# A change to a kernel

A Trainium2 kernel in Tile for eight cores. Each change is traced through the code before it is run; then its result is given, and at the end why.

## The inputs

From the reference program:

~~~python
kernel_name = 'mk_prb_d1_jaxref_r8_249ffe'
~~~

The reference program's inputs, by name, type and shape, before any split over the cores:

~~~text
L0_attn_u: bfloat16 [2, 2048, 128]
L0_attn_in_proj_w: bfloat16 [642, 128]
L0_attn_conv_w: bfloat16 [384, 1, 4]
L0_attn_conv_b: bfloat16 [384]
L0_attn_dt_bias: bfloat16 [2]
L0_attn_A_log: bfloat16 [2]
L0_attn_D_param: bfloat16 [2]
L0_attn_norm_w: bfloat16 [256]
L0_attn_out_proj_w: bfloat16 [128, 256]
L0_ffn_gate_w: bfloat16 [8, 128]
L0_ffn_w1: bfloat16 [8, 341, 128]
L0_ffn_w2: bfloat16 [8, 341, 128]
L0_ffn_w3: bfloat16 [8, 128, 341]
~~~

## The kernel

This version passes the check below.

~~~python
import contextlib
import numpy as np
import concourse.bass as bass
from concourse import mybir
BF = mybir.dt.bfloat16
F32 = mybir.dt.float32
ACT = mybir.ActivationFunctionType
ALU = mybir.AluOpType
ALL = ("core_a", "core_b", "hbm")
GROUPS = [list(range(8))]
M3 = (113, 113, 115)
CAP = 64
BUFS = {"m": 1, "h": 4, "acc0": 1, "acc1": 1, "acc2": 1}
def input_shard_spec():
    return {
        "L0_ffn_w1": (ALL, None, None),
        "L0_ffn_w2": (ALL, None, None),
        "L0_ffn_w3": (ALL, None, None),
    }
def core_table():
    t = np.zeros((8, 128, 8), np.float32)
    for r in range(8):
        j = r % 4
        t[r, :, 0] = 1.0 if j > 0 else 0.0
        t[r, :, 1] = 1.0 if j > 0 else 0.0
        t[r, :, 2] = 1.0 if j > 1 else 0.0
        t[r, :, 3] = 1.0 if j > 2 else 0.0
        t[r, :, 4] = 1.0 - t[r, :, 2]
        t[r, :, 5] = 1.0 - t[r, :, 3]
    return t
def kernel(tc, ins, outs):
    nc = tc.nc
    pe, dve, act, pool, sp = nc.tensor, nc.vector, nc.scalar, nc.gpsimd, nc.sync
    u = ins["L0_attn_u"].rearrange("b l d -> (b l) d")
    ins = {k: (v[tuple(slice(None) for _ in v.shape)]) for k, v in ins.items()}
    win = ins["L0_attn_in_proj_w"]
    pid = nc.partition_id()
    table = nc.inline_tensor(core_table(), name="core_table")
    AP = bass.AP
    with (
        tc.sbuf_pool(name="sb", bufs=1) as sb,
        tc.sbuf_pool(name="rot", bufs=3) as rot,
        tc.psum_pool(name="ps", bufs=1) as ps,
        contextlib.ExitStack() as stack,
    ):
        walls = [sb.tile([128, 8, 2 * m + 128], BF, name=f"wall{j}") for j, m in enumerate(M3)]
        sall = sb.tile([128, 8, 130], BF, name="sall")
        bigs = [sb.tile([128, 8, 256], BF, name=f"big{h}") for h in range(2)]
        cc = stack.enter_context(tc.collective(replica_groups=GROUPS, shared_outs=[t[:] for t in (*walls, sall, *bigs)], sems=6))
        ET = mybir.EngineType
        stack.enter_context(tc.manual_schedule(engines={ET.Activation, ET.Pool, ET.PE, ET.DVE, ET.SP}))
        incs = []
        def send(k, dst, src):
            incs.append(cc.remote_dma_broadcast_einops(dst[:], src, remote_sem=cc.sems[k], repeat="R p f -> S p R f"))
        def arrived(k, dst):
            cc.wait_inc(cc.sems[k], incs[k], acquire=[dst[:]])
        def bank(name, tag="m"):
            return ps.tile([128, 512], F32, name=name, tag=tag, bufs=BUFS[tag])
        def bankb(name, tag="m"):
            return ps.tile([128, 1024], BF, name=name, tag=tag, bufs=BUFS[tag])
        def bcast_row(ap1d, n):
            return ap1d.unsqueeze(0).broadcast_to([128, n])
        alog = sb.tile([128, 2], BF, name="alog")
        act.dma_start(out=alog[:], in_=bcast_row(ins["L0_attn_A_log"], 2))
        wx = sb.tile([128, 3, 128], BF, name="wx")
        act.dma_start(out=wx[:], in_=win[256:640, :].rearrange("(p j) c -> p j c", j=3))
        us = sb.tile([128, 5, 128], BF, name="us")
        pool.memset(us[:, 4, :], 0.0)
        dg = sb.tile([10, 128], BF, name="dg")
        pool.dma_start(out=dg[2:10, :], in_=ins["L0_ffn_gate_w"][:, :])
        pool.dma_start(out=dg[0:2, :], in_=win[640:642, :])
        dtb = sb.tile([128, 2], BF, name="dtb")
        act.dma_start(out=dtb[:], in_=bcast_row(ins["L0_attn_dt_bias"], 2))
        onesb = sb.tile([128, 512], BF, name="onesb")
        dve.memset(onesb[:], 1.0)
        sp.dma_start(out=us[:, 0:4, :].rearrange("p (h j) c -> p h (j c)", h=2), in_=u[bass.ds(pid * 512, 512), :].rearrange("(h p j) c -> p h (j c)", h=2, j=2))
        sp.dma_start(out=us[0:3, 4, :], in_=u[bass.ds(((pid + 7) % 8) * 512 + 509, 3), :])
        wz = sb.tile([128, 2, 128], BF, name="wz")
        w1n = sb.tile([115, 3, 128], BF, name="w1n")
        w2n = sb.tile([115, 3, 128], BF, name="w2n")
        w3n = sb.tile([128, 341], BF, name="w3n")
        for dst, src in ((w1n, ins["L0_ffn_w1"]), (w2n, ins["L0_ffn_w2"])):
            win3 = AP(tensor=src.tensor, offset=src.offset, ap=[[128, 115], [113 * 128, 3], [1, 128]])
            sp.dma_start(out=dst[:], in_=win3)
        sp.dma_start(out=w3n[:], in_=ins["L0_ffn_w3"][0, :, :])
        tab = sb.tile([128, 8], F32, name="tab")
        sp.dma_start(out=tab[:], in_=table[bass.ds(pid, 1), :, :].rearrange("o p k -> p (o k)"))
        cw = sb.tile([128, 384, 4], BF, name="cw")
        sp.dma_start(out=cw[:].rearrange("p o k -> p (o k)"), in_=ins["L0_attn_conv_w"].rearrange("o a k -> (o a k)").unsqueeze(0).broadcast_to([128, 1536]))
        nw = sb.tile([128, 2], BF, name="nw")
        sp.dma_start(out=nw[:], in_=ins["L0_attn_norm_w"].rearrange("(h p) -> p h", p=128))
        dpar = sb.tile([128, 2], BF, name="dpar")
        sp.dma_start(out=dpar[:], in_=bcast_row(ins["L0_attn_D_param"], 2))
        wo = sb.tile([128, 256], BF, name="wo")
        sp.dma_start(out=wo[:], in_=ins["L0_attn_out_proj_w"][:, :])
        cbr = sb.tile([128, 384], BF, name="cbr")
        dve.memset(cbr[:], 0.0)
        sp.dma_start(out=cbr[0:1, :], in_=ins["L0_attn_conv_b"].unsqueeze(0))
        sp.dma_start(out=wz[:], in_=win[0:256, :].rearrange("(p j) c -> p j c", j=2))
        cbc = sb.tile([128, 1], BF, name="cbc")
        for h in range(2):
            sp.dma_start(out=cbc[h * 64:(h + 1) * 64, :], in_=ins["L0_attn_conv_b"][320:384].unsqueeze(1))
        onesf = sb.tile([128, 128], F32, name="onesf")
        dve.memset(onesf[:], 1.0)
        epst = sb.tile([128, 1], F32, name="epst")
        dve.memset(epst[:], 1e-5)
        identb = sb.tile([128, 128], BF, name="identb")
        pool.affine_select(out=identb[:], in_=onesb[:, 0:128], pattern=[[1, 128]], compare_op=ALU.is_equal, fill=0.0, base=0, channel_multiplier=-1)
        upf = sb.tile([128, 128], F32, name="upf")
        pool.affine_select(out=upf[:], in_=onesf[:], pattern=[[1, 128]], compare_op=ALU.is_ge, fill=0.0, base=0, channel_multiplier=-1)
        wss = [sb.tile([128, 2 * m + 128], BF, name=f"ws{j}") for j, m in enumerate(M3)]
        for j, m in enumerate(M3):
            pool.memset(wss[j][96:128, 2 * m:2 * m + 128], 0.0)
        upb = sb.tile([128, 128], BF, name="upb")
        pool.affine_select(out=upb[:], in_=onesb[:, 0:128], pattern=[[1, 128]], compare_op=ALU.is_ge, fill=0.0, base=0, channel_multiplier=-1)
        iob = sb.tile([128, 128, 8], BF, name="iob")
        pool.iota(iob[:], pattern=[[1, 128], [0, 8]], base=1, channel_multiplier=0, allow_small_or_imprecise_dtypes=True)
        iota = sb.tile([128, 8], F32, name="iota")
        pool.iota(iota[:], pattern=[[1, 8]], base=0, channel_multiplier=0, allow_small_or_imprecise_dtypes=True)
        def warmup(n, tag="acc0"):
            warm = bank("warm", tag)
            for _ in range(n):
                pe.matmul(warm[:], lhsT=onesb[:, 0:128], rhs=onesb[:], start=True, stop=True)
        warmup(7)
        aneg = sb.tile([128, 2], F32, name="aneg")
        act.activation(out=aneg[:], in_=alog[:], func=ACT.Exp)
        wxT = sb.tile([128, 384], BF, name="wxT")
        wT = sb.tile([128, 4, 384], BF, name="wT")
        pwx = bankb("pwx", "h")
        ptd = bankb("ptd", "acc1")
        dgT = sb.tile([128, 10], BF, name="dgT")
        ptu = bankb("ptu")
        for i in range(4):
            pe.transpose(ptu[:, i * 128:(i + 1) * 128], us[:, i, :], identb[:])
        for j in range(3):
            pe.transpose(pwx[:, j * 128:(j + 1) * 128], wx[:, j, :], identb[:])
        uT = sb.tile([128, 512], BF, name="uT")
        unused = sb.tile([128, 1], F32, name="unused")
        act.activation(out=unused[:], in_=epst[:], func=ACT.Sqrt)
        dve.tensor_scalar(out=aneg[:], in0=aneg[:], scalar1=-1.0, scalar2=None, op0=ALU.mult)
        st6 = sb.tile([128, 5, 6], F32, name="st6")
        mv = sb.tile([128, 5, 2], F32, name="mv")
        for i in range(5):
            dve.bn_stats(st6[:, i, :], us[:, i, :])
        for i in range(5):
            dve.bn_aggr(mv[:, i, :], st6[:, i, :])
        rstd = sb.tile([128, 5], F32, name="rstd")
        pe.transpose(ptd[:, 0:10], dg[:, :], identb[0:10, 0:10])
        act.copy(uT[:], ptu[:, 0:512])
        act.copy(dgT[:], ptd[:, 0:10])
        act.activation(out=rstd[:], in_=mv[:, :, 1], func=ACT.Sqrt, bias=epst[:])
        act.activation(out=unused[:], in_=epst[:], func=ACT.Softplus)
        act.copy(wxT[:].rearrange("c (p j) -> c j p", j=3), pwx[:, 0:384].rearrange("c (j p) -> c j p", j=3))
        ptf = {}
        def expert_T(j):
            m = M3[j]
            pt = ptf[j] = ps.tile([128, 384], BF, name=f"ptf{j}", tag=("m", "h", "acc0")[j], bufs=BUFS[("m", "h", "acc0")[j]])
            pe.transpose(pt[:, 0:m], w1n[0:m, j, :], identb[0:m, 0:m])
            pe.transpose(pt[:, 128:128 + m], w2n[0:m, j, :], identb[0:m, 0:m])
            pe.transpose(pt[0:m, 256:384], w3n[:, j * 113:j * 113 + m], identb[:])
        def expert_copy(j):
            m, pt = M3[j], ptf[j]
            src = pt[:, 0:256].rearrange("p (a b) -> p a b", a=2)[:, :, 0:m]
            copy = (act.copy, act.copy, dve.tensor_copy)[j]
            copy(wss[j][:, 0:2 * m].rearrange("p (a b) -> p a b", a=2), src)
            copy(wss[j][0:m, 2 * m:2 * m + 128], pt[0:m, 256:384])
        dve.reciprocal(out=rstd[:], in_=rstd[:])
        pg = bank("pg", "acc1")
        pgv = pg[:, 0:40].rearrange("p (i e) -> p i e", i=4)
        for i in range(4):
            pe.matmul(pgv[:, i, :], lhsT=uT[:, i * 128:(i + 1) * 128], rhs=dgT[:], start=True, stop=True)
        pe.matmul(pg[:, 40:50], lhsT=onesb[:, 0:128], rhs=dgT[:], start=True, stop=True)
        lg = sb.tile([128, 4, 10], F32, name="lg")
        dve.tensor_tensor(out=lg[:], in0=pg[:, 40:50].unsqueeze(1).broadcast_to([128, 4, 10]), in1=mv[:, 0:4, 0].unsqueeze(2).broadcast_to([128, 4, 10]), op=ALU.mult)
        dve.tensor_tensor(out=lg[:], in0=pgv, in1=lg[:], op=ALU.subtract)
        dve.tensor_tensor(out=lg[:], in0=lg[:], in1=rstd[:, 0:4].unsqueeze(2).broadcast_to([128, 4, 10]), op=ALU.mult)
        dtl = sb.tile([128, 2, 4], F32, name="dtl")
        dve.tensor_tensor(out=dtl[:], in0=lg[:, :, 0:2].rearrange("p i h -> p h i"), in1=dtb[:].unsqueeze(2).broadcast_to([128, 2, 4]), op=ALU.add)
        dt = sb.tile([128, 2, 4], F32, name="dt")
        act.activation(out=dt[:], in_=dtl[:], func=ACT.Softplus)
        expert_T(0)
        expert_T(1)
        expert_T(2)
        expert_copy(0)
        expert_copy(1)
        act.activation(out=unused[:], in_=epst[:], func=ACT.Exp)
        dve.tensor_tensor(out=rstd[:, 4:5], in0=rstd[:, 4:5], in1=tab[:, 0:1], op=ALU.mult)
        xn = sb.tile([128, 5, 128], BF, name="xn")
        def normed(*chunks):
            for i in chunks:
                dve.tensor_scalar(out=xn[:, i, :], in0=us[:, i, :], scalar1=mv[:, i, 0:1], scalar2=rstd[:, i:i + 1], op0=ALU.subtract, op1=ALU.mult)
        normed(4, 0, 1)
        dtA = sb.tile([128, 2, 4], F32, name="dtA")
        dve.tensor_tensor(out=dtA[:], in0=dt[:], in1=aneg[:].unsqueeze(2).broadcast_to([128, 2, 4]), op=ALU.mult)
        dA = sb.tile([128, 2, 2, 4], BF, name="dA")
        dve.tensor_copy(dA[:, 0], dtA[:])
        dve.tensor_tensor(out=dA[:, 1], in0=dtA[:], in1=dA[:, 0], op=ALU.subtract)
        normed(2, 3)
        warmup(4, "acc2")
        pcum = bank("pcum", "acc1")
        for k in range(2):
            pe.matmul(pcum[:, 0:8], lhsT=upb[:], rhs=dA[:, k].rearrange("p h i -> p (h i)"), start=(k == 0), stop=(k == 1))
        cum = sb.tile([128, 2, 4], F32, name="cum")
        dve.tensor_copy(cum[:], pcum[:, 0:8].rearrange("p (h i) -> p h i", h=2))
        nw16 = sb.tile([128, 2], F32, name="nw16")
        pool.tensor_scalar(out=nw16[:], in0=nw[:], scalar1=16.0, scalar2=None, op0=ALU.mult)
        for k in range(4):
            pool.tensor_tensor(out=wT[:, k, :], in0=wxT[:], in1=cw[:, :, k], op=ALU.mult)
            if k in (1, 2):
                send(k - 1, walls[k - 1], wss[k - 1][:])
        prs = [bank("pr"), bank("pr", "h")]
        def rows(h):
            for i in range(4):
                for k in range(2):
                    pe.matmul(prs[h][:, i * 128:(i + 1) * 128], lhsT=dA[:, k, h, i:i + 1].broadcast_to([128, 128]), rhs=upb[:], start=(k == 0), stop=(k == 1))
        rows(0)
        ptx = bankb("ptx", "acc2")
        pe.transpose(ptx[:, 512:516], xn[0:4, 4, :], identb[0:4, 0:4])
        for i in range(4):
            pe.transpose(ptx[:, i * 128:(i + 1) * 128], xn[:, i, :], identb[:])
        rows(1)
        xT = sb.tile([128, 516], BF, name="xT")
        expert_copy(2)
        send(2, walls[2], wss[2][:])
        cbf = sb.tile([128, 1], F32, name="cbf")
        pool.tensor_copy(cbf[:], cbc[:])
        c2w = sb.tile([128, 4, 2, 64], BF, name="c2w")
        for a in range(2):
            pool.tensor_copy(c2w[:, :, a, :], wT[:, :, 320:384])
        DM = sb.tile([128, 2, 4, 128], BF, name="DM")
        for h in range(2):
            pool.tensor_tensor(out=DM[:, h], in0=upf[:].unsqueeze(1).broadcast_to([128, 4, 128]), in1=dt[:, h, :].unsqueeze(2).broadcast_to([128, 4, 128]), op=ALU.mult)
        act.copy(xT[:, 1:4], ptx[:, 512:515])
        for h in range(2):
            act.copy(xT[:, 4 + h * 256:260 + h * 256].rearrange("c (p j) -> c j p", j=2), ptx[:, h * 256:(h + 1) * 256].rearrange("c (j p) -> c j p", j=2))
        L = sb.tile([128, 2, 4, 128], BF, name="L")
        Ld = sb.tile([128, 2, 4, 128], BF, name="Ld")
        Ec = sb.tile([128, 4, 128], F32, name="Ec")
        def decay(h):
            prv = prs[h][:].rearrange("p (i t) -> p i t", i=4)
            ag = rot.tile([128, 4, 128], F32, name="ag", tag="ag", bufs=2)
            dve.tensor_tensor(out=ag[:], in0=prv, in1=cum[:, h, :].unsqueeze(2).broadcast_to([128, 4, 128]), op=ALU.subtract)
            act.activation(out=Ec[h * 64:(h + 1) * 64], in_=prv[h * 64:(h + 1) * 64], func=ACT.Exp)
            act.activation(out=L[:, h], in_=ag[:], func=ACT.Exp)
        decay(0)
        wzT = sb.tile([128, 256], BF, name="wzT")
        woT = sb.tile([128, 2, 128], BF, name="woT")
        pxs = {}
        def taps(*ks):
            for k in ks:
                for i in range(4):
                    if i not in pxs:
                        pxs[i] = bank("px", "h" if i < 3 else "acc0")
                    if k < 0:
                        pe.matmul(pxs[i][:, 0:320], lhsT=onesb[:, 0:128], rhs=cbr[:, 0:320], start=True, stop=False)
                    else:
                        pe.matmul(pxs[i][:, 0:320], lhsT=xT[:, i * 128 + k + 1:i * 128 + k + 129], rhs=wT[:, k, 0:320], start=False, stop=(k == 3))
        m8 = sb.tile([128, 4, 8], F32, name="m8")
        for i in range(4):
            dve.max(out=m8[:, i, :], in_=lg[:, i, 2:10])
        ed = sb.tile([128, 4], F32, name="ed")
        dve.tensor_tensor(out=ed[:], in0=m8[:, :, 1], in1=m8[:, :, 0], op=ALU.subtract)
        ix = sb.tile([128, 4, 8], mybir.dt.uint32, name="ix")
        for i in range(4):
            dve.max_index(out=ix[:, i, :], in_max=m8[:, i, :], in_values=lg[:, i, 2:10])
        mask = sb.tile([128, 32], BF, name="mask")
        pm = sb.tile([128, 4, 8], BF, name="pm")
        ovi = sb.tile([1, 1], mybir.dt.int32, name="ovi")
        def positions():
            pos = bank("pos", "acc1")
            pe.matmul(pos[:, 0:32], lhsT=upb[:], rhs=mask[:], start=True, stop=True)
            pe.matmul(pos[:, 32:64], lhsT=onesb[:, 0:128], rhs=mask[:], start=True, stop=True)
            dve.tensor_tensor(out=pm[:].rearrange("p i e -> p (i e)"), in0=pos[:, 0:32], in1=mask[:], op=ALU.mult)
            dve.tensor_reduce(out=ovi[:], in_=pos[0:1, 32:64], axis=mybir.AxisListType.X, op=ALU.max)
        P = [sb.tile([128, 2, CAP, 8], BF, name=f"P{h}") for h in range(2)]
        Pw = [sb.tile([128, 2, CAP, 8], BF, name=f"Pw{h}") for h in range(2)]
        PT = [sb.tile([128, 8, 128], BF, name=f"PT{h}") for h in range(2)]
        PTs = sb.tile([128, 8, 128], BF, name="PTs")
        xg = [sb.tile([128, 2, 512], BF, name=f"xg{h}") for h in range(2)]
        def select(hf, base=0):
            for jj in range(2):
                dve.tensor_tensor(out=P[hf][:, jj], in0=iob[:, base:base + CAP, :], in1=pm[:, 2 * hf + jj, :].unsqueeze(1).broadcast_to([128, CAP, 8]), op=ALU.is_equal)
        def gather(hf, g, copy, tag="m"):
            px = bank("pgx", tag)
            pv = px[:].rearrange("c (e j s) -> c e j s", e=4, j=2)
            for jj in range(2):
                pe.matmul(pv[:, :, jj, :], lhsT=xn[:, 2 * hf + jj, :], rhs=P[hf][:, jj, :, 4 * g:4 * g + 4].rearrange("p s e -> p e s"), start=True, stop=True)
            copy(xg[hf][:, g, :], px[:])
        def weigh(hf, eng):
            for jj in range(2):
                eng.tensor_tensor(out=Pw[hf][:, jj], in0=P[hf][:, jj], in1=route[:, 2 * hf + jj, :].unsqueeze(1).broadcast_to([128, CAP, 8]), op=ALU.mult)
        def turn(hf, tag="h", dst=None):
            dst = PT[hf] if dst is None else dst
            pt = bankb("ptp", tag)
            for e in range(8):
                pe.transpose(pt[:, e * 128:(e + 1) * 128], Pw[hf][:, :, :, e].rearrange("p j s -> p (j s)"), identb[:])
            act.copy(dst[:].rearrange("p e t -> p (e t)"), pt[:])
        decay(1)
        taps(-1, 0)
        ixf = sb.tile([128, 4, 2], F32, name="ixf")
        dve.tensor_copy(ixf[:], ix[:, :, 0:2])
        oh = sb.tile([128, 2, 4, 8], F32, name="oh")
        for k in range(2):
            dve.tensor_tensor(out=oh[:, k], in0=iota[:].unsqueeze(1).broadcast_to([128, 4, 8]), in1=ixf[:, :, k].unsqueeze(2).broadcast_to([128, 4, 8]), op=ALU.is_equal)
        dve.tensor_tensor(out=mask[:].rearrange("p (i e) -> p i e", i=4), in0=oh[:, 0], in1=oh[:, 1], op=ALU.add)
        taps(1)
        positions()
        taps(2)
        select(0)
        act.activation(out=ed[:], in_=ed[:], func=ACT.Exp)
        act.activation(out=unused[:], in_=epst[:], func=ACT.Silu)
        for h in range(2):
            dve.tensor_scalar(out=L[:, h], in0=L[:, h], scalar1=1.0, scalar2=None, op0=ALU.min)
            pool.tensor_tensor(out=Ld[:, h], in0=L[:, h], in1=DM[:, h], op=ALU.mult)
        taps(3)
        gather(0, 0, dve.tensor_copy)
        gather(0, 1, dve.tensor_copy, "h")
        ptz = bankb("ptz", "acc1")
        for h in range(2):
            pe.transpose(ptz[:, 256 + h * 128:384 + h * 128], wo[:, h * 128:(h + 1) * 128], identb[:])
        for j in range(2):
            pe.transpose(ptz[:, j * 128:(j + 1) * 128], wz[:, j, :], identb[:])
        for j in range(3):
            arrived(j, walls[j])
        xB = sb.tile([128, 4, 320], BF, name="xB")
        for i in range(4):
            act.activation(out=xB[:, i, :], in_=pxs[i][:, 0:320], func=ACT.Silu)
        C2 = sb.tile([128, 512], BF, name="C2")
        def conv_c():
            pc = bank("pc", "acc2")
            for k in range(4):
                pe.matmul(pc[:], lhsT=c2w[:, k].rearrange("p a b -> p (a b)"), rhs=xT[:, k + 1:k + 513], start=(k == 0), stop=(k == 3))
            act.activation(out=C2[:], in_=pc[:], func=ACT.Silu, bias=cbf[:])
        sz = sb.tile([128, 2, 512], BF, name="sz")
        def gate_z(h, tag="m"):
            pz = bank("pz", tag)
            pe.matmul(pz[:], lhsT=wzT[:, h * 128:(h + 1) * 128], rhs=xT[:, 4:516], start=True, stop=True)
            act.activation(out=sz[:, h, :], in_=pz[:], func=ACT.Silu)
        units = [(hf, g, j) for hf in range(2) for g in range(2) for j in range(3)]
        youts = [ps.tile([128, 2, 128], F32, name=f"yout{jj}", tag=f"acc{jj + 1}", bufs=1) for jj in range(2)]
        live = {}
        ys = {}
        def first(n, tag="h"):
            hf, g, j = units[n]
            m, wv = M3[j], walls[j]
            p1 = bank("p1", tag)
            for e in range(4):
                pe.matmul(p1[0:m, e * 128:(e + 1) * 128], lhsT=wv[:, 4 * g + e, 0:m], rhs=xg[hf][:, g, e * 128:(e + 1) * 128], start=True, stop=True)
            s1 = rot.tile([128, 512], BF, name="s1", tag="s1" + tag, bufs=BUFS[tag] + 2)
            act.activation(out=s1[0:m, :], in_=p1[0:m, :], func=ACT.Silu)
            live[n] = s1
        def second(n, tag="h"):
            hf, g, j = units[n]
            m, wv = M3[j], walls[j]
            p2 = bank("p2", tag)
            for e in range(4):
                pe.matmul(p2[0:m, e * 128:(e + 1) * 128], lhsT=wv[:, 4 * g + e, m:2 * m], rhs=xg[hf][:, g, e * 128:(e + 1) * 128], start=True, stop=True)
            a = rot.tile([128, 512], BF, name="a", tag="a" + tag, bufs=BUFS[tag])
            dve.tensor_tensor(out=a[0:m, :], in0=live[n][0:m, :], in1=p2[0:m, :], op=ALU.mult)
            live[n] = a
        def third(n, tag="acc0"):
            hf, g, j = units[n]
            m, wv = M3[j], walls[j]
            if j == 0:
                ys[hf, g] = bank("y", tag)
            y, a = ys[hf, g], live.pop(n)
            for e in range(4):
                pe.matmul(y[:, e * 128:(e + 1) * 128], lhsT=a[0:m, e * 128:(e + 1) * 128], rhs=wv[0:m, 4 * g + e, 2 * m:2 * m + 128],
                          start=(j == 0 and e == 0), stop=(j == 2), skip_group_check=True)
        def keep(hf, g, copy, tag="ysb", bufs=4):
            ysb = rot.tile([128, 512], BF, name="ysb", tag=tag, bufs=bufs)
            copy(ysb[:], ys[hf, g][:])
            ys[hf, g] = ysb
        def add_input():
            for hf in range(2):
                for jj in range(2):
                    pe.matmul(youts[jj][:, hf, :], lhsT=identb[:], rhs=us[:, 2 * hf + jj, :], start=(hf == 0), stop=False, skip_group_check=True)
        def combine(hf, g, src=None):
            ysb = ys.pop((hf, g))
            src = PT[hf] if src is None else src
            for e in range(4):
                for jj in range(2):
                    r = slice(jj * 64, (jj + 1) * 64)
                    pe.matmul(youts[jj][:, hf, :], lhsT=src[r, 4 * g + e, :], rhs=ysb[r, e * 128:(e + 1) * 128],
                              start=False, stop=True, skip_group_check=True)
        def spill(hf):
            select(hf, CAP)
            weigh(hf, pool)
            turn(hf, "m", PTs)
            for g in range(2):
                gather(hf, g, act.copy)
                for j in range(3):
                    n = units.index((hf, g, j))
                    first(n, "m")
                    second(n, "m")
                    third(n, "h")
                keep(hf, g, act.copy, "ysm", 1)
                combine(hf, g, PTs)
        o = outs[0].rearrange("b l d -> (b l) d").rearrange("(r h p j) c -> h p r (j c)", r=8, h=2, j=2)
        def finish_half(hf):
            res = sb.tile([128, 2, 128], BF, name=f"res{hf}")
            for jj in range(2):
                i = 2 * hf + jj
                dve.scalar_tensor_tensor(out=res[:, jj, :], in0=pms[:, i * 128:(i + 1) * 128], scalar=rr[:, i:i + 1], in1=youts[jj][:, hf, :], op0=ALU.mult, op1=ALU.add)
            send(4 + hf, bigs[hf], res[:].rearrange("p j c -> p (j c)"))
        def store_half(hf):
            arrived(4 + hf, bigs[hf])
            for q in range(2):
                sp.dma_start(out=o[hf][:, 4 * q:4 * q + 4, :], in_=bigs[hf][:, 4 * q:4 * q + 4, :])
        BT = sb.tile([64, 512], BF, name="BT")
        Bw = sb.tile([128, 4, 2, 64], BF, name="Bw")
        Mt = sb.tile([128, 2, 4, 128], BF, name="Mt")
        R = sb.tile([128, 3, 128], F32, name="R")
        pay = sb.tile([128, 130], BF, name="pay")
        pp = sb.tile([128, 4], F32, name="pp")
        S4 = sb.tile([128, 512], F32, name="S4")
        G = sb.tile([128, 4, 128], BF, name="G")
        st = sb.tile([128, 4, 128], BF, name="st")
        CE = sb.tile([128, 512], BF, name="CE")
        sel = sb.tile([128, 3, 128], BF, name="sel")
        selD = sb.tile([128, 3, 2], BF, name="selD")
        cf = sb.tile([128, 2], F32, name="cf")
        sin = sb.tile([128, 128], F32, name="sin")
        yg = sb.tile([128, 2, 512], BF, name="yg")
        sq = sb.tile([128, 2, 512], BF, name="sq")
        rr = sb.tile([128, 4], F32, name="rr")
        rsx = sb.tile([128, 4], F32, name="rsx")
        rsg = sb.tile([128, 4], mybir.dt.int32, name="rsg")
        rst = sb.tile([128, 4], F32, name="rst")
        pms = sb.tile([128, 512], F32, name="pms")
        held = {}
        def bt():
            ptb = bankb("ptb", "h")
            for i in range(4):
                pe.transpose(ptb[0:64, i * 128:(i + 1) * 128], xB[:, i, 256:320], identb[:])
            act.copy(BT[:], ptb[0:64, 0:512])
        def weighted_b():
            w127 = sb.tile([128, 2, 4], BF, name="w127")
            dve.tensor_tensor(out=w127[:], in0=L[:, :, :, 127], in1=dt[:], op=ALU.mult)
            for h in range(2):
                dve.tensor_tensor(out=Bw[:, :, h, :], in0=xB[:, :, 256:320], in1=w127[:, h, :].unsqueeze(2).broadcast_to([128, 4, 64]), op=ALU.mult)
        def decays():
            dve.memset(pp[:, 0:1], 1.0)
            dve.tensor_copy(pp[:, 1:2], Ec[:, 0, 127:128])
            for i in range(1, 3):
                dve.tensor_tensor(out=pp[:, i + 1:i + 2], in0=pp[:, i:i + 1], in1=Ec[:, i, 127:128], op=ALU.mult)
            dve.tensor_tensor(out=pay[:, 128:130].bitcast(F32), in0=pp[:, 3:4], in1=Ec[:, 3, 127:128], op=ALU.mult)
        def state_products():
            psS = bank("psS")
            for i in range(4):
                for h in range(2):
                    pe.matmul(psS[h * 64:(h + 1) * 64, i * 128:(i + 1) * 128], lhsT=Bw[:, i, h, :], rhs=xB[:, i, h * 128:(h + 1) * 128], start=True, stop=True)
            act.copy(S4[:], psS[:])
        def states():
            for i in range(1, 4):
                dst = R[:, i, :] if i < 3 else pay[:, 0:128]
                src = R[:, i - 1, :] if i > 1 else S4[:, 0:128]
                dve.scalar_tensor_tensor(out=dst, in0=src, scalar=Ec[:, i, 127:128], in1=S4[:, i * 128:(i + 1) * 128], op0=ALU.mult, op1=ALU.add)
            send(3, sall, pay[:])
        def scaled_c():
            pool.tensor_tensor(out=CE[:], in0=C2[:], in1=Ec[:].rearrange("p i t -> p (i t)"), op=ALU.mult)
        def gram():
            pgm = bank("pgm", "h")
            for i in range(4):
                pe.matmul(pgm[:, i * 128:(i + 1) * 128], lhsT=BT[:, i * 128:(i + 1) * 128], rhs=C2[0:64, i * 128:(i + 1) * 128], start=True, stop=True)
            act.copy(G[:].rearrange("p i t -> p (i t)"), pgm[:])
        def mix(h):
            dve.tensor_tensor(out=Mt[:, h], in0=Ld[:, h], in1=G[:], op=ALU.mult)
            pool.tensor_tensor(out=Mt[:, h], in0=Mt[:, h], in1=DI[:, h, :].unsqueeze(1).broadcast_to([128, 4, 128]), op=ALU.add)
        def carry():
            mine = bass.ds((pid // 4) * 4, 3)
            dve.tensor_copy(selD[:], sall[:, mine, 128:130])
            dve.tensor_tensor(out=sel[:], in0=sall[:, mine, 0:128], in1=tab[:, 1:4].unsqueeze(2).broadcast_to([128, 3, 128]), op=ALU.mult)
            dve.tensor_tensor(out=cf[:], in0=selD[:].bitcast(F32)[:, 1:3, 0], in1=tab[:, 2:4], op=ALU.mult)
            dve.tensor_tensor(out=cf[:], in0=cf[:], in1=tab[:, 4:6], op=ALU.add)
            dve.scalar_tensor_tensor(out=sin[:], in0=sel[:, 0, :], scalar=cf[:, 0:1], in1=sel[:, 1, :], op0=ALU.mult, op1=ALU.add)
        def carry_states():
            dve.scalar_tensor_tensor(out=st[:, 0, :], in0=sin[:], scalar=cf[:, 1:2], in1=sel[:, 2, :], op0=ALU.mult, op1=ALU.add)
            for i in range(1, 4):
                dve.scalar_tensor_tensor(out=st[:, i, :], in0=st[:, 0, :], scalar=pp[:, i:i + 1], in1=(R[:, i - 1, :] if i > 1 else S4[:, 0:128]), op0=ALU.mult, op1=ALU.add)
        def local_outputs(h):
            py = held[h] = bank("py", ("m", "h")[h])
            hs = slice(h * 64, (h + 1) * 64)
            for i in range(4):
                pe.matmul(py[:, i * 128:(i + 1) * 128], lhsT=xB[:, i, h * 128:(h + 1) * 128], rhs=Mt[:, h, i, :], start=(i == 0), stop=False, skip_group_check=True)
        def carried_outputs(h):
            hs = slice(h * 64, (h + 1) * 64)
            for i in range(4):
                pe.matmul(held[h][:, i * 128:(i + 1) * 128], lhsT=st[hs, i, :], rhs=CE[hs, i * 128:(i + 1) * 128], start=False, stop=True, skip_group_check=True)
            dve.tensor_tensor(out=yg[:, h, :], in0=held[h][:], in1=sz[:, h, :], op=ALU.mult)
        def squares(h):
            pool.tensor_tensor(out=sq[:, h, :], in0=yg[:, h, :], in1=yg[:, h, :], op=ALU.mult)
        def square_sums():
            pss = held["pss"] = bank("pss", "h")
            sqv = sq[:].rearrange("p h (q t j) -> p h q j t", q=2, j=2)
            for i in range(4):
                for h in range(2):
                    pe.matmul(pss[:, i:i + 1], lhsT=sqv[:, h, i // 2, i % 2, :], rhs=onesb[:, 0:1], start=(h == 0), stop=(h == 1))
            dve.tensor_scalar(out=rsx[:], in0=pss[:, 0:4], scalar1=256e-5, scalar2=None, op0=ALU.add)
            dve.tensor_scalar(out=rsg[:], in0=rsx[:].bitcast(mybir.dt.int32), scalar1=1, scalar2=None, op0=ALU.logical_shift_right)
            dve.tensor_scalar(out=rr[:].bitcast(mybir.dt.int32), in0=rsg[:], scalar1=-1.0, scalar2=float(0x5F3759DF), op0=ALU.mult, op1=ALU.add)
        def newton():
            for _ in range(2):
                pool.tensor_tensor(out=rst[:], in0=rr[:], in1=rr[:], op=ALU.mult)
                pool.tensor_tensor(out=rst[:], in0=rst[:], in1=rsx[:], op=ALU.mult)
                pool.tensor_scalar(out=rst[:], in0=rst[:], scalar1=-0.5, scalar2=1.5, op0=ALU.mult, op1=ALU.add)
                pool.tensor_tensor(out=rr[:], in0=rr[:], in1=rst[:], op=ALU.mult)
        def project():
            pm = held["pm"] = bank("pm")
            ygv = yg[:].rearrange("p h (q t j) -> p h q j t", q=2, j=2)
            for i in range(4):
                for h in range(2):
                    pe.matmul(pm[:, i * 128:(i + 1) * 128], lhsT=ygv[:, h, i // 2, i % 2, :], rhs=woT[:, h, :], start=(h == 0), stop=(h == 1))
            act.copy(pms[:], pm[:])
        tw = sb.tile([128, 2, 4], F32, name="tw")
        route = sb.tile([128, 4, 8], BF, name="route")
        def routes():
            dve.tensor_scalar(out=tw[:, 1], in0=ed[:], scalar1=1.0, scalar2=None, op0=ALU.add)
            dve.reciprocal(out=tw[:, 0], in_=tw[:, 1])
            dve.tensor_tensor(out=tw[:, 1], in0=ed[:], in1=tw[:, 0], op=ALU.mult)
            for k in range(2):
                dve.tensor_tensor(out=oh[:, k], in0=oh[:, k], in1=tw[:, k].unsqueeze(2).broadcast_to([128, 4, 8]), op=ALU.mult)
            dve.tensor_tensor(out=route[:], in0=oh[:, 0], in1=oh[:, 1], op=ALU.add)
        DI = sb.tile([128, 2, 128], BF, name="DI")
        for h in range(2):
            pool.tensor_tensor(out=DI[:, h, :], in0=identb[:], in1=dpar[:, h:h + 1].broadcast_to([128, 128]), op=ALU.mult)
        def out_weights():
            for h in range(2):
                act.activation(out=woT[:, h, :], in_=ptz[:, 256 + h * 128:384 + h * 128], func=ACT.Copy, scale=nw16[:, h:h + 1])
        conv_c()
        first(0)
        weighted_b()
        bt()
        routes()
        weigh(0, pool)
        state_products()
        first(1)
        decays()
        scaled_c()
        second(0)
        first(2)
        gram()
        states()
        select(1)
        second(1)
        act.copy(wzT[:].rearrange("c (p j) -> c j p", j=2), ptz[:, 0:256].rearrange("c (j p) -> c j p", j=2))
        first(3)
        out_weights()
        mix(0)
        arrived(3, sall)
        plan = {
            0: [lambda: mix(1), lambda: gather(1, 0, act.copy, "h"), lambda: gate_z(0)],
            1: [carry, lambda: gate_z(1, "h"), lambda: weigh(1, pool)],
            2: [carry_states, lambda: keep(0, 0, act.copy), lambda: gather(1, 1, act.copy)],
            3: [lambda: turn(0, "m"), add_input],
            4: [lambda: local_outputs(0), lambda: carried_outputs(0), lambda: local_outputs(1), lambda: carried_outputs(1)],
            5: [lambda: squares(0), lambda: combine(0, 0), lambda: keep(0, 1, act.copy), lambda: squares(1)],
            6: [square_sums, newton, project],
            7: [lambda: combine(0, 1)],
            8: [lambda: keep(1, 0, act.copy)],
            11: [lambda: keep(1, 1, act.copy)],
        }
        before = {6: [lambda: turn(1)]}
        for n in range(12):
            if n + 4 < 12:
                first(n + 4)
            if n + 2 < 12:
                second(n + 2)
            for f in before.get(n, ()):
                f()
            third(n)
            for f in plan.get(n, ()):
                f()
            if n == 5:
                over = nc.values_load(ovi[0:1, 0:1], engines=(ET.Activation, ET.Pool, ET.PE, ET.DVE), min_val=0, max_val=128)
            if n == 9:
                with tc.If(over > CAP, preferred_fallthrough_block=False):
                    spill(0)
                combine(1, 0)
                finish_half(0)
        last = ys.pop((1, 1))
        with tc.If(over > CAP, preferred_fallthrough_block=False):
            spill(1)
        ys[1, 1] = last
        combine(1, 1)
        finish_half(1)
        for hf in range(2):
            store_half(hf)
~~~

## The check

Each version is built for the chip and then run in the instruction-level simulator with its race detector on. The run must end, and the outputs must be finite and agree with the reference within bounds. A version can fail by a data race, a semaphore race, a deadlock, NaN or inf, wrong values, a read of memory that it has not written, or a refusal by the build. The simulator fills memory that was never written with NaN and refuses most reads of bytes that still belong to an earlier tile. Tile gives a tile its slot at its first write; tiles of one tag take their slots in the order in which the code first writes them, while other ready work may be reordered; a deadlock over slots is found when the kernel is built.

## Change 1, to the kernel above

~~~diff
--- before.py
+++ after.py
@@ -386,14 +386,14 @@
         def spill(hf):
             select(hf, CAP)
             weigh(hf, pool)
-            turn(hf, "m", PTs)
+            turn(hf, "h", PTs)
             for g in range(2):
-                gather(hf, g, act.copy)
+                gather(hf, g, act.copy, "h")
                 for j in range(3):
                     n = units.index((hf, g, j))
-                    first(n, "m")
-                    second(n, "m")
-                    third(n, "h")
+                    first(n)
+                    second(n)
+                    third(n)
                 keep(hf, g, act.copy, "ysm", 1)
                 combine(hf, g, PTs)
         o = outs[0].rearrange("b l d -> (b l) d").rearrange("(r h p j) c -> h p r (j c)", r=8, h=2, j=2)
@@ -568,7 +568,7 @@
                 second(n + 2)
             for f in before.get(n, ()):
                 f()
-            third(n)
+            third(n, "m" if n == 9 else "acc0")
             for f in plan.get(n, ()):
                 f()
             if n == 5:
@@ -578,11 +578,9 @@
                     spill(0)
                 combine(1, 0)
                 finish_half(0)
-        last = ys.pop((1, 1))
+        combine(1, 1)
         with tc.If(over > CAP, preferred_fallthrough_block=False):
             spill(1)
-        ys[1, 1] = last
-        combine(1, 1)
         finish_half(1)
         for hf in range(2):
             store_half(hf)
~~~

### Trace

1. The diff, in order.
 - `spill`: `turn(hf, "m", PTs)` becomes `"h"`. The gather moves from tag m to h. `first` and `second` move from m to h, which also moves their rot tiles from `s1m`/`am` to `s1h`/`ah`. `third` moves from h to acc0.
 - Main loop: at n = 9 only, `third` gets tag "m", so the bank y for (hf, g) = (1, 1) moves from acc0 to m.
 - Tail: `combine(1, 1)` moves ahead of the second `If`, and the save and restore through `last` goes.
 - No semaphore, send or access pattern changes. PSUM bank counts (m 1, h 4, acc0 to acc2 1 each) stay the same.

2. Which units are affected? `units` has 12 entries, and index 9 is (1, 1, 0). `third` takes a bank only under `if j == 0`, at n = 0, 3, 6 and 9. So the tag at n = 10 and 11 is ignored, and those trips accumulate into `ys[1, 1]`, now in m. `keep(1, 1, act.copy)` at n = 11 reads it.

3. Is the m bank free at n = 9? Its users, in order: `gate_z(0)` at n = 0, `gather(1, 1, act.copy)` at n = 2, `turn(0, "m")` at n = 3, `local_outputs(0)` at n = 4 with its last read in `carried_outputs(0)`, and `project` at n = 6. `project` ends with `act.copy(pms[:], pm[:])`, the last access to that tile. `finish_half` reads `pms`, not `pm`. Trips 7 and 8 take no m bank. So y(1, 1) waits only for that copy, issued three trips earlier. Nothing else asks for m before or after the keep at n = 11, since `spill` no longer uses m. Closed.

4. Is acc0 free for the spill? y(1, 0) is taken at n = 6 and read out by `keep(1, 0, act.copy)` at n = 8. The `If` stands at n = 9, and y(1, 1) is no longer in acc0. Inside `spill(0)`, g = 0 takes acc0 at j = 0, and j = 1 and 2 accumulate. `keep(hf, g, act.copy, "ysm", 1)` reads it, and g = 1 then takes the bank again. With y(1, 1) left in acc0 the spill's `third` would have waited for a keep that comes after the block; the move to m removes that cycle. Closed by `"m" if n == 9`.

5. Are four h banks enough inside the spill? At n = 9 the last main-loop p1 is from `first(11)` at n = 7, and the last p2 is from `second(11)` at n = 9, ahead of the `If`. Both have their reader in the same function. `pss`, `py` of h = 1 and `ptp` of `turn(1)` were last read by n = 6. In the spill, `turn` ends in `act.copy(dst...)`, `gather` in `copy(xg...)`, `first` in the Silu and `second` in the multiply. Each bank is released by an instruction emitted before the next group. h holds nothing across the block.

6. The rot tiles need more care. `s1h` has 4 + 2 = 6 slots. s1(11) is read by `second(11)` before the block, so none is held. `ah` has 4 slots. `third(9)` has popped a(9), but a(10) and a(11) wait for `third(10)` and `third(11)`, which come after the `If`. The spill makes six `a` tiles. Can they get slots?
 - Before the block: a(8) and a(9) released, a(10) and a(11) held, so two slots are free.
 - Spill unit 0 takes one, and `third(0)` releases it. Unit 1 takes one, and `third(1)` releases it.
 - Unit 2 needs a third allocation. Slots come from a free pool, so it takes one that unit 0 or 1 gave back. At most one spill `a` is live at a time in program order, so two free slots suffice.
 - A strict ring would instead hand unit 2 the slot of a(10), whose reader stands behind the block, and the build would find a cycle. The scheduler's allocation is described as from the free pool, so this reading does not hold. It is the thinnest place in the change.

7. Do Python keys collide? `spill(0)` uses `live[0..5]`, all popped by n = 5, and leaves `live[10]` and `live[11]` alone. It writes `ys[0, 0]` and `ys[0, 1]`, popped by the combines at n = 5 and 7, and its own `combine` pops them again. `ys[1, 1]` is untouched in `spill(0)`, so `third(10)` finds the m bank.

8. The tail: `combine(1, 1)` pops the SBUF copy kept at n = 11. `spill(1)` then sets `ys[1, 0]` and `ys[1, 1]` afresh at j = 0 and pops both. The removed `last` lines protected a value that is now consumed beforehand. `combine(1, 1)` reads `PT[1]`, which `spill` does not write, because `turn` is given `PTs`. `finish_half(1)` still follows all of it.

9. Does the reordered sum change values? `combine` uses `start=False` into `youts`, and `add_input` opened each bank with `start=(hf == 0)`. The Trainium skill's PSUM page says a matmul without `first_mm` adds where the bit is set. No `first_mm` falls into acc1 or acc2 between the two places, so either order adds the same terms, apart from rounding.

10. Accumulation flags in the moved banks: y(1, 1) starts with `start=(j == 0 and e == 0)`. Per the same page that clears the whole 2 KiB bank on all quadrants written. The output has 128 partitions, so e = 1 to 3 overwrite and j = 1 and 2 add. The spill's own start falls in acc0, another bank, so it cannot clear bits of the open group in m.

11. Overwritten SBUF: `spill(0)` rewrites `P[0]`, `Pw[0]` and `xg[0]`, whose main readers ended with unit 5 and `turn(0)`. `spill(1)` rewrites `xg[1]` after `second(11)`. Tile tracks these accesses. Operands keep their shapes: ptp is BF [128, 1024] and the others F32 [128, 512], each 2 KiB, one bank. PE writes PSUM; ACT and DVE read it. No Pool instruction gains a PSUM operand. SBUF shrinks by three `s1m` slots and one `am` slot.

12. Weighing: y(1, 1) in m, the spill's y in acc0 and the combine order all close. The riskiest new access is the spill's third `a` tile in `ah` while a(10) and a(11) are live. It closes on `live.pop(n)` in each spill `third`, with slots handed out from a free pool. If slots rotated strictly, the failure would be a deadlock at build. The forecast is a pass.

Verdict before the run: it passes the check (chance of passing: 77 in 100).

### Result

The version deadlocked.

~~~text
concourse.bass_interp.DeadlockException: Deadlock detected!
Tile a_897 (needed by I-866, BassTileConditionalBlock from kernel.py::577) is waiting for a slot of tag 'ah' of pool 'rot' (bufs=4); only 2 of that tag's slots are held (by a_846, a_859), but this control-flow block can't start until as many are free as its body uses.
If the tiles on a line above must be live at the same time, raise bufs= for their tag or give some of them another tag.
Core 0, ins I-1019, InstMatmult from kernel.py::384 deadlocked waiting for instruction I-866, BassTileConditionalBlock from kernel.py::577 to start in instruction I-1019
Core 0, ins I-1019, InstMatmult from kernel.py::384 deadlocked waiting for instruction I-1017, InstMatmult from kernel.py::384 to start in instruction I-1019
Core 0, ins I-1020, InstMatmult from kernel.py::384 deadlocked waiting for instruction I-1019, InstMatmult from kernel.py::384 to start in instruction I-1020
Core 0, ins I-1022, InstMatmult from kernel.py::384 deadlocked waiting for instruction I-1020, InstMatmult from /opt
~~~

## Trying a fix

The block at 577 is the first `If`, with `spill(0)`. The message says that tag 'ah' has 4 slots, 2 are held by a_846 and a_859, and the block cannot start until as many are free as its body uses. At n = 9, `second(10)` and `second(11)` have made their tiles, while `third(10)` and `third(11)` stand after the block; the held pair is likely these. The spill makes six `a` tiles, and a_897 is likely one. Two free slots do not cover the block's need, so step 6's reuse argument fails. The line is `second(n)` in `spill`. Line 384, the matmul in `combine`, only waits behind I-866; the message is cut there. The spill's `a` needs a tag that nothing holds across the block. Its PSUM bank can stay in h, since m holds y(1, 1).

~~~diff
--- before.py
+++ after.py
@@ -350,5 +350,5 @@
             act.activation(out=s1[0:m, :], in_=p1[0:m, :], func=ACT.Silu)
             live[n] = s1
-        def second(n, tag="h"):
+        def second(n, tag="h", slot="h"):
             hf, g, j = units[n]
             m, wv = M3[j], walls[j]
@@ -356,5 +356,5 @@
             for e in range(4):
                 pe.matmul(p2[0:m, e * 128:(e + 1) * 128], lhsT=wv[:, 4 * g + e, m:2 * m], rhs=xg[hf][:, g, e * 128:(e + 1) * 128], start=True, stop=True)
-            a = rot.tile([128, 512], BF, name="a", tag="a" + tag, bufs=BUFS[tag])
+            a = rot.tile([128, 512], BF, name="a", tag="a" + slot, bufs=BUFS[slot])
             dve.tensor_tensor(out=a[0:m, :], in0=live[n][0:m, :], in1=p2[0:m, :], op=ALU.mult)
             live[n] = a
@@ -393,5 +393,5 @@
                     n = units.index((hf, g, j))
                     first(n)
-                    second(n)
+                    second(n, slot="m")
                     third(n)
                 keep(hf, g, act.copy, "ysm", 1)
~~~

Tag `am` is used only in `spill`, so the block no longer waits for `third(10)` or `third(11)`. One slot suffices: each spill `third` reads its `a` before the next `second`. The added slot is 1 KiB per partition, within what the original kernel held. Tags h, `s1h` and acc0 have their readers ahead of both blocks, and the message names none of them. The remaining risk is a race or wait hidden by the deadlock. Chance of passing: 88 in 100.

The patched version passed the check.

The run confirms that keeping the spill's `a` tiles off `ah` closes the deadlock, with every PSUM bank that the spill takes for itself still in h and acc0; the patched version was not run on a chip. The patch cures the fault for the check. It gives up only the part of the change that moved these tiles into `ah`, and with it one saved slot of SBUF. The block's exact demand on `ah` stays unshown.

## Why change 1 failed

What decides the case is the rule in the message: a block starts only when as many slots of a tag are free as the tiles first written in its body use. Tile treats an `If` as one discrete unit. The demand on `ah` is not printed. It is not the raw count of tiles, since six successive ones pass on the single slot of `am`; it exceeds two, and is likely the four slots of the tag. In the original kernel `second(n, "m")` put these tiles into `am`, which the main loop does not touch.

On a chip. The build stops while the instructions are being ordered, so no program exists and nothing reaches a chip.

The trace in hindsight. Step 6 failed. It found the right tag, the four slots and both held tiles, and even saw that a cycle could arise, but closed with "two free slots suffice" because "At most one spill `a` is live at a time in program order". That assumed that the tiles inside the `If` could be given slots one by one, as in straight-line code. Its alternative, a strict ring, was also the wrong mechanism: the block never starts, so no spill unit reaches a third allocation. The check needed was the block's whole demand on `ah` against the slots held by tiles whose last reader stands after it. Step 12 repeated the closure. Step 4 asked of acc0 which tile is held across the block; step 6 asked the same of `ah`, but set the free slots against the live tiles instead of that demand. Steps 3, 7 and 8 recount correctly.

To carry over. When a change moves tiles in a Tile `If` body to another tag, SBUF tags derived from it included, or makes a tile of a tag that the body uses live across the block, list the tiles of that tag written before the block and last read after it. Where, as here, `manual_schedule` keeps the block in its place and the body does not itself use the listed tiles, the remaining slots must cover the block's whole demand at its start, not just its peak of live tiles in program order.
